# A change to a kernel

A Trainium2 kernel in raw Bass. Each change is traced through the code before it is run; then its result is given, and at the end why.

## The inputs

From the reference program:

~~~python
kernel_name = 'mk_audio_tower_d1_tok_audfeat512_r4_d92cd5'
~~~

The reference program's inputs, by name, type and shape:

~~~text
x: float32 [16, 750, 128]
L0_tok_W1: float32 [128, 512]
L0_tok_b1: float32 [512]
L0_tok_W2: float32 [512, 512]
L0_tok_b2: float32 [512]
L0_tok_W3: float32 [512, 1]
L0_tok_b3: float32 [1]
L0_attn_gamma: float32 [128]
L0_attn_beta: float32 [128]
L0_attn_wq1: float32 [512, 128]
L0_attn_wqd: float32 [512, 3]
L0_attn_wk1: float32 [512, 128]
L0_attn_wkd: float32 [512, 3]
L0_attn_wv1: float32 [512, 128]
L0_attn_wvd: float32 [512, 3]
L0_attn_wout: float32 [128, 512]
L0_ffn_gate_w: float32 [128, 16]
L0_ffn_w1: float32 [16, 128, 512]
L0_ffn_b1: float32 [16, 512]
L0_ffn_w2: float32 [16, 512, 128]
L0_ffn_b2: float32 [16, 128]
L0_ffn_sw1: float32 [128, 512]
L0_ffn_sb1: float32 [512]
L0_ffn_sw2: float32 [512, 128]
L0_ffn_sb2: float32 [128]
~~~

## The kernel

This version passes the check below. Parts that the changes do not touch are left out, as marked.

~~~python
import concourse.bass as bass
from concourse import mybir
from contextlib import ExitStack
F32 = mybir.dt.float32
F32R = mybir.dt.float32r
I32 = mybir.dt.int32
U32 = mybir.dt.uint32
BF16 = mybir.dt.bfloat16
ALU = mybir.AluOpType
ACT = mybir.ActivationFunctionType
AX_X = mybir.AxisListType.X
B, T, C = 16, 750, 128
N = T // 2
PT_ = 125
TT_, NT = T // PT_, N // PT_
D = 512
DC = D // 128
# ... lines 18 to 27 left out
def wait(eng, sem, value):
    if isinstance(value, int) and value <= 0:
        return
    eng.wait_ge(sem, value)
# ... lines 32 to 35 left out
def cap(value, most):
    return min(value, most) if isinstance(value, int) else value
def valid(m):
    return not isinstance(m, int) or 0 <= m < B
def build(nc, x, tW1, tb1, tW2, tb2, tW3, tb3, gamma, beta, wq1, wqd, wk1, wkd, wv1, wvd, wout,
          gate_w, ew1, eb1, ew2, eb2, sw1, sb1, sw2, sb2, out):
    ctx = ExitStack()
    with ctx:
        ctx.enter_context(nc.allow_non_contiguous_dma(reason="short vectors, once"))
        def sb(name, shape, dt=F32):
            return ctx.enter_context(nc.sbuf_tensor(name, shape, dt))
        mid = ctx.enter_context(ExitStack())
        def sbm(name, shape, dt=F32):
            return mid.enter_context(nc.sbuf_tensor(name, shape, dt))
        def sem(name):
            return ctx.enter_context(nc.semaphore(name))
        z_dram = nc.dram_tensor("z_scratch", (B, DC, T), F32, kind="Internal").ap()
        table = nc.dram_tensor("token_table", (TOK, ROW), F32, kind="Internal").ap()
        probs_dram = nc.dram_tensor("probs_scratch", (B, E, N), F32, kind="Internal").ap()
        table_b = table.rearrange("(b n) c -> b n c", n=N)
        bank = [ctx.enter_context(nc.psum_tensor(f"bank{i}", [128, 512], F32)) for i in range(8)]
        ident = sb("ident", [128, 128])
        gammac = sb("gammac", [128, 1])
        betac = sb("betac", [128, 1])
        sb1c = sb("sb1c", [128, DC])
        mhalf = sb("mhalf", [PT_, NT])
        probsT = sb("probsT", [128, 2 * N])
        idx = sb("idx", [PT_, E, NT], U32)
        thr = sb("thr", [128, 1], I32)
        cnt = sb("cnt", [128, 4])
        same = sb("same", [128, 128])
# ... lines 67 to 74 stand in the diff
        SW2 = sbm("SW2", [128, DC, 128])
        sb2b = sbm("sb2b", [PT_, C])
        nbias = sbm("nbias", [PT_, HEADS, N])
        grid0 = sbm("grid0", [PT_, N])
        grid1 = sbm("grid1", [PT_, N])
# ... lines 80 to 93 stand in the diff
            w3rep = sb_("w3rep", [128, DC, 32])
            b1c = sb_("b1c", [128, DC])
            b2c = sb_("b2c", [128, DC])
            b3c = sb_("b3c", [B, 1])
            wraw = sb_("wraw", [128, 3, DC, 128])
            wvtap = sb_("wvtap", [128, 3, DC, 128])
            woraw = sb_("woraw", [128, D])
            dist = sb_("dist", [PT_, N])
            zrow = sb_("zrow", [B, DC, T])
            imp = sb_("imp", [B, T])
            isum = sb_("isum", [B, 2])
            ones_t = sb_("ones_t", [B, T])
            cs = sb_("cs", [B, T + 1])
            X = sb_("X", [PT_, 2, TT_, C])
            xThl = sb_("xThl", [128, 2, 2, NE], F32R)
            h1 = sb_("h1", [128, DC, NE])
            h1hl = sb_("h1hl", [128, 2, 2, DC, NE], F32R)
            h2 = sb_("h2", [128, 2, DC, N])
            zsb = sb_("zsb", [128, 2, N])
            s_w = sem("s_tok_weights")
            s_w2 = sem("s_other_weights")
            s_wf = sem("s_first_weights")
# ... lines 116 to 121 stand in the diff
            s_prep = sem("s_scaled_weights")
            s_wt = sem("s_weights_transposed")
            s_wc = sem("s_weights_copied")
            s_x = [sem(f"s_x_loaded{u}") for u in range(2)]
            s_xp = sem("s_xT_in_psum")
            s_xt = sem("s_xT_ready")
            s_h1 = sem("s_h1_in_psum")
            s_g1 = sem("s_h1_ready")
            s_h2 = sem("s_h2_in_psum")
            s_g2 = sem("s_h2_ready")
            s_z = sem("s_z_in_psum")
            s_zc = sem("s_z_copied")
            s_zs = [sem(f"s_z_stored{u}") for u in range(2)]
            s_zl = sem("s_z_loaded")
            s_zsum = sem("s_z_steps")
# ... lines 137 to 150 stand in the diff
                for n, w in enumerate((wq1, wk1, wv1)):
                    sp.dma_start(wraw[:, n], w.rearrange("(m p) d -> p m d", p=128)).then_inc(s_w2, 16)
                for n, w in enumerate((wqd, wkd)):
                    sp.dma_start(qkd[:, n], w.rearrange("(m p) a -> p m a", p=128)).then_inc(s_w2, 16)
                sp.dma_start(vd[:], wvd.rearrange("(m p) a -> p m a", p=128)).then_inc(s_w2, 16)
                sp.dma_start(woraw[:], wout).then_inc(s_w2, 16)
                sp.dma_start(gammac[:], gamma.rearrange("(p o) -> p o", o=1)).then_inc(s_w2, 16)
                sp.dma_start(betac[:], beta.rearrange("(p o) -> p o", o=1)).then_inc(s_w2, 16)
                sp.dma_start(gate[:], gate_w).then_inc(s_w2, 16)
                sp.dma_start(SW1[:], sw1).then_inc(s_w2, 16)
                sp.dma_start(SW2[:], sw2.rearrange("(k p) n -> p k n", p=128)).then_inc(s_w2, 16)
                sp.dma_start(sb1c[:], sb1.rearrange("(m p) -> p m", p=128)).then_inc(s_w2, 16)
                sp.dma_start(sb2b[:], sb2.rearrange("(o n) -> o n", o=1).broadcast_to([PT_, C])).then_inc(s_w2, 16)
                sp.dma_start(X[:, 1], x[1].rearrange("(k p) c -> p k c", p=PT_)).then_inc(s_x[1], 16)
                with sp.Fori(0, B // 2) as i:
                    for u in range(2):
                        for half in range(2):
                            sp.wait_ge(s_zc, 4 * i + 2 * u + half + 1)
                            sp.dma_start(z_dram[2 * i + u, :, half * N:(half + 1) * N],
                                         zsb[0:128:32, half]).then_inc(s_zs[half], 16)
# ... lines 171 to 180 left out
            def _(pool):
# ... lines 182 to 184 left out
                                        pattern=[[-1, 128]], channel_multiplier=1).then_inc(s_id, 1)
                nc.gpsimd.iota(dist[:], pattern=[[-1, N]], base=N - PT_, channel_multiplier=1,
                               allow_small_or_imprecise_dtypes=True).then_inc(s_pool, 1)
                nc.gpsimd.iota(grid0[:], pattern=[[1, N]], base=0, channel_multiplier=0,
                               allow_small_or_imprecise_dtypes=True).then_inc(s_pool, 1)
                nc.gpsimd.iota(grid1[:], pattern=[[1, N]], base=1, channel_multiplier=0,
                               allow_small_or_imprecise_dtypes=True).then_inc(s_pool, 1)
                pool.wait_ge(s_pool, 4)
                nc.gpsimd.memset(grid1[:, N - 1:N], 1e30).then_inc(s_pool, 1)
                nc.gpsimd.memset(mhalf[:], -0.5).then_inc(s_pool, 1)
                nc.gpsimd.memset(ones_t[:], 1.0).then_inc(s_pool, 1)
                nc.gpsimd.memset(cs[:, 0:1], 0.0).then_inc(s_pool, 1)
                for h, slope in enumerate(slopes(HEADS)):
                    nc.gpsimd.tensor_scalar(nbias[:, h], dist[:], slope, None, ALU.mult).then_inc(s_pool, 1)
                    pool.wait_ge(s_pool, 9 + 2 * h)
                    nc.gpsimd.affine_select(out=nbias[:, h], in_=nbias[:, h], compare_op=ALU.is_ge, fill=MASKED,
                                            base=N - PT_, pattern=[[-1, N]], channel_multiplier=1).then_inc(s_pool, 1)
                pool.wait_ge(s_w2, 16 * OTHER_W)
                nc.gpsimd.tensor_scalar(qkd[:, 0], qkd[:, 0], -(DH ** -0.5), None, ALU.mult).then_inc(s_prep, 1)
                for a in range(3):
# ... lines 205 to 213 stand in the diff
                    pe.wait_ge(s_xt, 2 * g + 2)
                    for m in range(DC):
                        wait(pe, s_g1, 4 * g + m - 1)
                        for n, (a, b) in enumerate(PASSES):
                            last = nc.tensor.matmul(bank[2 + m % 2][:, :NE], W1hl[:, a, m * 128:(m + 1) * 128],
                                                    xThl[:, p, b], start=(n == 0), stop=(n == 2))
                        last.then_inc(s_h1, 1)
                def layer2(g, p, ms):
                    pe.wait_ge(s_hs, 4 * g + 4)
                    for m in ms:
                        wait(pe, s_g2, 4 * g + m - 1)
                        for k in range(DC):
                            for n, (a, b) in enumerate(PASSES):
                                last = nc.tensor.matmul(bank[4 + m % 2][:, :NE],
                                                        W2hl[:, a, k, m * 128:(m + 1) * 128], h1hl[:, p, b, k],
                                                        start=(k == 0 and n == 0), stop=(k == DC - 1 and n == 2))
                        last.then_inc(s_h2, 1)
                def layer3(g, p):
                    pe.wait_ge(s_g2, 4 * g + 4)
                    wait(pe, s_zc, g - 1)
# ... lines 234 to 242 left out
                pe.wait_ge(s_ws, 1)
                layer1(0, 0)
                pe.wait_ge(s_w3, 1)
                pe.wait_ge(s_ws, 2)
                def two_batches(i):
                    for s in range(4):
# ... lines 249 to 252 left out
                        wait(pe, s_xt, 2 * g)
# ... lines 254 to 267 left out
                for n, (src, _) in enumerate(jobs):
                    wait(pe, s_wc, n - 3)
# ... lines 270 to 278 left out
            def _(act):
                def gelu1(g, p):
                    for m in range(DC):
# ... lines 282 to 284 left out
                        nc.scalar.activation(h1[:, m], bank[2 + m % 2][:, :NE], ACT.Gelu,
                                             bias=b1c[:, m:m + 1]).then_inc(s_g1, 1)
                def gelu2(g, p, ms):
                    for m in ms:
# ... lines 289 to 291 left out
                        nc.scalar.activation(h2[:, p, m], bank[4 + m % 2][:, :N], ACT.Gelu,
                                             bias=b2c[:, m:m + 1]).then_inc(s_g2, 1)
                act.wait_ge(s_wf, 32)
                gelu1(0, 0)
                act.wait_ge(s_w, 16 * TOK_W)
# ... lines 297 to 305 left out
                act.wait_ge(s_zsum, 3)
                nc.scalar.activation(imp[:], zrow[:, 0], ACT.Sigmoid, bias=b3c[:, 0:1]).then_inc(s_sig, 1)
            @block.vector
            def _(dve):
                def split_x(g, p):
                    dve.wait_ge(s_xp, g + 1)
                    wait(dve, s_h1, 4 * g - 4)
                    nc.vector.tensor_copy(xThl[:, p, 0, :N], bank[p][:, :N]).then_inc(s_xt, 1)
                    dve.wait_ge(s_xt, 2 * g + 1)
                    nc.vector.tensor_tensor(xThl[:, p, 1, :N], bank[p][:, :N], xThl[:, p, 0, :N],
                                            ALU.subtract).then_inc(s_xt, 1)
                def split_h(g, p):
                    wait(dve, s_h2, 4 * g - 4)
                    for c in (0, 2):
                        dve.wait_ge(s_g1, 4 * g + c + 2)
                        nc.vector.tensor_copy(h1hl[:, p, 0, c:c + 2], h1[:, c:c + 2]).then_inc(s_hs, 1)
                        dve.wait_ge(s_hs, 4 * g + c + 1)
                        nc.vector.tensor_tensor(h1hl[:, p, 1, c:c + 2], h1[:, c:c + 2], h1hl[:, p, 0, c:c + 2],
                                                ALU.subtract).then_inc(s_hs, 1)
                nc.vector.memset(zsb[:, 0, 0:4], 0.0).then_inc(s_xpad, 1)
                dve.wait_ge(s_xpad, 1)
# ... lines 327 to 341 stand in the diff
                        g, p = 4 * i + s, s % 2
                        split_x(g + 1, 1 - p)
                        split_h(g + 1, 1 - p)
                        dve.wait_ge(s_z, g + 1)
                        if s < 2:
                            dve.wait_ge(s_zs[p], 16 * (2 * i))
                        else:
                            dve.wait_ge(s_zs[p], 16 * (2 * i + 1))
# ... lines 350 to 356 stand in the diff
                    dve.wait_ge(s_zsum, c)
                dve.wait_ge(s_sig, 1)
                nc.vector.tensor_scalar(imp[:], imp[:], TEMP, None, ALU.add).then_inc(s_zsum, 1)
                dve.wait_ge(s_zsum, 4)
                nc.vector.reduce_sum(isum[:, 0:1], imp[:], AX_X).then_inc(s_zsum, 1)
                dve.wait_ge(s_zsum, 5)
                nc.vector.reciprocal(isum[:, 1:2], isum[:, 0:1]).then_inc(s_zsum, 1)
                dve.wait_ge(s_zsum, 6)
                nc.vector.tensor_scalar(imp[:], imp[:], isum[:, 1:2], float(N), ALU.mult, ALU.mult).then_inc(s_zsum, 1)
                dve.wait_ge(s_zsum, 7)
                dve.wait_ge(s_pool, 8)
                nc.vector.tensor_tensor_scan(cs[:, 1:T + 1], ones_t[:], imp[:], 0.0, ALU.mult,
                                             ALU.add).then_inc(s_zsum, 1)
                dve.wait_ge(s_cp, 1)
                nc.vector.tensor_copy(csT[:].rearrange("p k b -> p (k b)"), bank[4][:PT_, :2 * TT_ * B])
        with ExitStack() as two:
            def sb_(name, shape, dt=F32):
                return two.enter_context(nc.sbuf_tensor(name, shape, dt))
            def sem(name):
                return two.enter_context(nc.semaphore(name))
# ... lines 377 to 382 stand in the diff
            X2 = sb_("X2", [PT_, 2, TT_, C])
            csb = sb_("csb", [PT_, 2 * TT_])
            cellmax = sb_("cellmax", [PT_, N])
            overlap = sb_("overlap", [PT_, 2, N])
            Wt = sb_("Wt", [PT_, TT_, N])
            lnstat = sb_("lnstat", [PT_, NT, 6])
            lnmv = sb_("lnmv", [PT_, NT, 2])
            lnve = sb_("lnve", [PT_, NT])
            lnr = sb_("lnr", [PT_, NT])
            gstat = sb_("gstat", [PT_, NT, 6])
            gmv = sb_("gmv", [PT_, NT, 2])
            gve = sb_("gve", [PT_, NT])
# ... lines 395 to 401 stand in the diff
            V = sb_("V", [PT_, 2, NT, D])
            P = sb_("P", [PT_, 4, 2 * N])
            nmax = sb_("nmax", [PT_, 4, NT])
            psum_ = sb_("psum_", [PT_, 4, NT])
            prec = sb_("prec", [PT_, 4, NT])
            PT = sb_("PT", [PT_, 4, 2 * N])
            OT = sb_("OT", [128, DC, N])
            row = sb_("row", [PT_, NT, ROW])
            tT = sb_("tT", [128, N])
            lg = sb_("lg", [PT_, NT, E])
            lmax = sb_("lmax", [PT_, NT])
            lsum = sb_("lsum", [PT_, NT])
            lrec = sb_("lrec", [PT_, NT])
            pTs = sb_("pTs", [E, N])
            bS, bT, bO = (bank[0], bank[1]), (bank[2], bank[3]), bank[4]
            G0, G1, G2 = bank[5], bank[6], bank[7]
            s_x2 = [sem(f"s_x2_loaded{u}") for u in range(2)]
            s_csb = sem("s_cs_of_batch")
            s_cm = sem("s_cellmax_ready")
            s_ov = sem("s_overlap_ready")
            s_wt = sem("s_pool_weights_ready")
            s_ein = sem("s_pooled_in_psum")
            s_lnd = sem("s_ln_dve_steps")
# ... lines 425 to 430 stand in the diff
            s_t1 = sem("s_tap1_ready")
            s_qk = sem("s_qk_ready")
            s_vp = sem("s_v_in_psum")
            s_v = sem("s_v_ready")
            s_sp = sem("s_scores_in_psum")
            s_s = sem("s_scores_ready")
            s_ex = sem("s_exp_ready")
            s_rc = sem("s_recip_ready")
            s_pn = sem("s_probs_normalised")
            s_tp = sem("s_probs_transposed_in_psum")
            s_pt0 = sem("s_probsT0_ready")
            s_pt1 = sem("s_probsT1_ready")
            s_pv = sem("s_pv_in_psum")
            s_o = sem("s_attended_ready")
            s_wo = sem("s_projected_in_psum")
            s_g = sem("s_residual_and_gate_steps")
            s_gp = sem("s_gate_ln_rsqrt_steps")
            s_ttp = sem("s_tT_in_psum")
            s_tt = sem("s_tT_ready")
            s_lp = sem("s_logits_in_psum")
# ... lines 451 to 472 left out
            def _(sp):
                def body(b, u):
# ... lines 475 to 486 left out
                    if valid(m):
                        sp.wait_ge(s_tt, m + 1)
                        sp.dma_start(tTall[:, bass.ds(m * N, N)], tT[:]).then_inc(s_tts, 16)
# ... lines 490 to 499 left out
            def _(pe):
                def scores(b, h):
                    c, r = h // 2, DH * (h % 2)
                    pe.wait_ge(s_qk, 8 * b + 2 * c + 2)
                    for unit, tiles in enumerate(((2,), (0, 1))):
# ... lines 505 to 511 left out
                def transpose_probs(b, h):
# ... lines 513 to 521 left out
                    for at, (i, j) in enumerate(((1, 1), (2, 1), (2, 2))):
# ... lines 523 to 526 left out
                def attend(b, c, u):
                    pe.wait_ge(s_pt0, 8 * b + 2 * c + 2)
                    pe.wait_ge(s_pt1, 8 * b + 2 * c + 2)
                    pe.wait_ge(s_v, 3 * b + 3)
                    wait(pe, s_o, 4 * b + c)
                    for j, at in enumerate((0, N, 2 * N - PT_)):
                        for h in (2 * c, 2 * c + 1):
                            r, w = DH * (h % 2), N - j * PT_
                            last = nc.tensor.matmul(bO[r:r + DH, j * PT_:N], V[:, u, j, h * DH:(h + 1) * DH],
                                                    PT[:, h % 4, at:at + w], start=(j == 0), stop=(j == NT - 1))
                    last.then_inc(s_pv, 1)
                def project_qk(m, c, u):
                    pe.wait_ge(s_xt, m + 1)
                    for n, g in enumerate((G0, G1)):
                        if n == 0 and c > 0:
                            wait(pe, s_v, 3 * m + c)
                        elif n == 0:
                            wait(pe, s_qk, 8 * m - 1)
                        else:
                            wait(pe, s_qk, 8 * m + 2 * c)
                            if c == 0:
# ... lines 548 to 560 stand in the diff
                    pe.wait_ge(s_x2[u], (m - u) * 8 + 16)
                    wait(pe, s_xt, m)
                    wait(pe, s_tt, m - 3)
                    for t in range(NT):
                        for k in range(TT_):
                            last = nc.tensor.matmul(G2[:PT_, t * C:(t + 1) * C], Wt[:, k, t * PT_:(t + 1) * PT_],
                                                    X2[:, u, k], start=(k == 0), stop=(k == TT_ - 1))
                    last.then_inc(s_ein, 1)
                def transpose_tokens(src, done):
                    for t in range(NT):
                        last = nc.tensor.transpose(G2[:, t * PT_:(t + 1) * PT_], src[:, t, 0:C], ident[:PT_, :PT_])
                    last.then_inc(done, 1)
                def body(b, u):
                    v_ = 1 - u
                    for h in range(HEADS):
                        if valid(b):
                            scores(b, h)
                        if h < 2 and valid(b - 1):
                            transpose_probs(b - 1, HEADS - 2 + h)
                        if h >= 2 and valid(b):
                            transpose_probs(b, h - 2)
# ... lines 582 to 589 left out
                        if h == 1 and valid(b - 2):
                            m = b - 2
                            pe.wait_ge(s_qk, cap(8 * b + 8, 8 * B))
# ... lines 593 to 595 left out
                                                           ident[:PT_, :PT_])
                            last.then_inc(s_pp, 1)
                        if h in (0, 2) and valid(b - 1):
                            attend(b - 1, 2 + h // 2, v_)
                        if h in (4, 6) and valid(b):
                            attend(b, h // 2 - 2, u)
                        if h == 3 and valid(b - 1):
                            m = b - 1
                            pe.wait_ge(s_o, 4 * m + 4)
                            pe.wait_ge(s_lnd, cap((2 * LN + 1) * (b + 2) + 1, (2 * LN + 1) * B))
                            for t in range(NT):
                                for c in range(DC):
                                    last = nc.tensor.matmul(G2[:PT_, t * C:(t + 1) * C],
                                                            OT[:, c, t * PT_:(t + 1) * PT_], WOT[:, c],
                                                            start=(c == 0), stop=(c == DC - 1))
                            last.then_inc(s_wo, 1)
                        if h == 4 and valid(b + 2):
                            m = b + 2
                            pe.wait_ge(s_lnd, (2 * LN + 1) * (m + 1))
                            wait(pe, s_g, (LN + 1) * (m - 3) + 1)
                            transpose_tokens(n2, s_xtp)
                        if h == 6 and valid(b - 1):
                            m = b - 1
                            pe.wait_ge(s_g, (LN + 1) * (m + 1))
                            pe.wait_ge(s_xt, cap(b + 3, B))
                            transpose_tokens(row, s_ttp)
                        if h == 7 and valid(b - 1):
                            m = b - 1
                            pe.wait_ge(s_tt, m + 1)
                            pe.wait_ge(s_qk, cap(8 * (b + 1) + 6, 8 * B))
                            wait(pe, s_pc, cap(m, B))
                            for t in range(NT):
# ... lines 628 to 633 stand in the diff
                def body(b, u):
                    for h in range(HEADS):
                        if valid(b):
                            n = 8 * b + h
                            for q, i in enumerate(ORDER):
                                w = (i + 1) * PT_
                                act.wait_ge(s_s, 3 * n + q + 1)
                                nc.scalar.activation(P[:, h % 4, SEG[q]:SEG[q] + w], P[:, h % 4, SEG[q]:SEG[q] + w],
                                                     ACT.Exp, bias=nmax[:, h % 4, q:q + 1], scale=-1.0,
                                                     accum_out=psum_[:, h % 4, q:q + 1]).then_inc(s_ex, 1)
                        m = b if h >= 2 else b - 1
                        if valid(m):
                            n, hh = 8 * m + (h - 2) % 8, (h - 2) % 4
                            act.wait_ge(s_tp, 2 * n + 2)
                            wait(act, s_pv, 4 * m + ((h - 2) % 8) // 2 - 1)
                            nc.scalar.copy(PT[:, hh, N:2 * N], bT[1][:PT_, :N]).then_inc(s_pt1, 1)
                        m, c = (b, 3) if h == 0 else (b + 1, h // 2 - 1)
                        if h % 2 == 0 and valid(m):
                            for q in range(2):
                                n = 8 * m + 2 * c + q
                                act.wait_ge(s_qkp, n + 1)
                                wait(act, s_t1, n - 1)
                                nc.scalar.activation(tap0[:, q], (G0, G1)[q][:, 0:N], ACT.Copy,
                                                     scale=qkd[:, q, c, 0:1]).then_inc(s_t0, 1)
                        m, c = (b, h // 2 - 2) if h >= 4 else (b - 1, h // 2 + 2)
                        if h % 2 == 0 and valid(m):
                            act.wait_ge(s_pv, 4 * m + c + 1)
                            wait(act, s_wo, m)
                            nc.scalar.copy(OT[:, c], bO[:, :N]).then_inc(s_o, 1)
                        if h >= 2 and valid(b + 3):
                            m, k = b + 3, h - 2
                            act.wait_ge(s_ov, 6 * m + k + 1)
                            wait(act, s_ein, m)
                            nc.scalar.activation(Wt[:, k], overlap[:, k % 2], ACT.Relu).then_inc(s_wt, 1)
                        if h in (3, 5, 7) and valid(b + 1):
                            m, t = b + 1, (h - 3) // 2
                            act.wait_ge(s_vp, 3 * m + t + 1)
                            wait(act, s_pv, 4 * (m - 1))
                            nc.scalar.copy(V[:, 1 - u, t], G0[:PT_, :]).then_inc(s_v, 1)
# ... lines 673 to 681 stand in the diff
                            wait(act, s_tts, 16 * m)
                            wait(act, s_lp, m)
                            nc.scalar.copy(tT[:], G2[:, :N]).then_inc(s_tt, 1)
                        if h == 7 and valid(b - 1):
                            m = b - 1
                            act.wait_ge(s_lm, 2 * m + 2)
                            nc.scalar.activation(lg[:], lg[:], ACT.Exp).then_inc(s_le, 1)
# ... lines 689 to 695 stand in the diff
                    pool.wait_ge(sem_, n + 1)
                    nc.gpsimd.tensor_tensor(r[:], ve[:], mhalf[:], ALU.pow).then_inc(sem_, 1)
                def body(b, u):
                    for h in range(HEADS):
                        if valid(b + 2):
                            m, base = b + 2, (2 * LN + 1) * (b + 2)
                            if h == 1:
                                rsqrt(lnve, lnr, lnmv, s_lnp, 4 * m, s_lnd, base + 7)
                            if h == 2:
                                rsqrt(lnve, lnr, lnmv, s_lnp, 4 * m + 2, s_lnd, base + LN + 7)
                        if h == 4 and valid(b - 1):
                            m = b - 1
                            rsqrt(gve, gr, gmv, s_gp, 2 * m, s_g, (LN + 1) * m + 7)
                bodies(pool, body)
            @block.vector
            def _(dve):
                def ln_stats(src, stat, mv, s, n):
                    for t in range(NT):
                        nc.vector.bn_stats(stat[:, t], src(t)).then_inc(s, 1)
                    for t in range(NT):
                        wait_apart(dve, s, n + t + 1, s_on[0])
                        nc.vector.bn_aggr(mv[:, t], stat[:, t]).then_inc(s, 1)
                def ln_apply(dst, src, mv, r, s):
                    for t in range(NT):
                        nc.vector.tensor_scalar(dst[:, t, 0:C], src(t), mv[:, t, 0:1], r[:, t:t + 1],
                                                ALU.subtract, ALU.mult).then_inc(s, 1)
                def body(b, u):
                    for h in range(HEADS):
                        m = b if h else b - 1
                        if valid(m):
# ... lines 726 to 729 left out
                            for q, i in enumerate(ORDER):
# ... lines 731 to 733 left out
                        if valid(b):
                            n = 8 * b + h
                            wait(dve, s_tp, 2 * (n - 3))
                            for q, i in enumerate(ORDER):
# ... lines 738 to 740 left out
                                nc.vector.tensor_tensor_reduce(
                                    out=P[:, h % 4, SEG[q]:SEG[q] + w], in0=bS[min(q, 1)][:PT_, at:at + w],
                                    in1=nbias[:, h, (2 - i) * PT_:N], scale=1.0, scalar=MASKED, op0=ALU.add,
# ... lines 744 to 761 left out
                        if h % 2 == 0 and valid(m):
                            for q in range(2):
                                n = 8 * m + 2 * c + q
                                ps = (G0, G1)[q]
# ... lines 766 to 768 left out
                                                               op0=ALU.mult, op1=ALU.add).then_inc(s_t1, 1)
                                dve.wait_ge(s_t1, n + 1)
                                wait(dve, s_sp, 16 * (m - 1) + 4 * c + 4)
                                nc.vector.scalar_tensor_tensor(out=QK[:, q, c], in0=ps[:, 2:N + 2],
                                                               scalar=qkd[:, q, c, 2:3], in1=tap1[:, q],
                                                               op0=ALU.mult, op1=ALU.add).then_inc(s_qk, 1)
                        if h == 1 and valid(b + 2):
                            m, base = b + 2, (2 * LN + 1) * (b + 2)
                            dve.wait_ge(s_ein, m + 1)
                            nc.vector.tensor_copy(Hall[:, m], G2[:PT_, :NT * C].rearrange("p (t c) -> p t c", c=C)
                                                  ).then_inc(s_lnd, 1)
                            wait_apart(dve, s_lnd, base + 1, s_on[0])
                            ln_stats(lambda t: Hall[:, m, t], lnstat, lnmv, s_lnd, base + 1)
                        if h == 2 and valid(b + 2):
                            m, base = b + 2, (2 * LN + 1) * (b + 2)
                            dve.wait_ge(s_lnp, 4 * m + 2)
                            ln_apply(n1, lambda t: Hall[:, m, t], lnmv, lnr, s_lnd)
                            dve.wait_ge(s_lnd, base + LN + 1)
                            ln_stats(lambda t: n1[:, t], lnstat, lnmv, s_lnd, base + LN + 1)
                        if h == 3 and valid(b + 2):
                            m, base = b + 2, (2 * LN + 1) * (b + 2)
# ... lines 790 to 795 stand in the diff
                            wait(dve, s_ps, 16 * m)
                            nc.vector.tensor_copy(pTs[:], G1[:E, :N]).then_inc(s_pc, 1)
                        if h == 1 and valid(b + 3):
                            m = b + 3
                            wait(dve, s_wt, 6 * m)
                            nc.vector.tensor_copy(csb[:], csT[:, :, m]).then_inc(s_csb, 1)
                        if h == 3 and valid(b - 1):
                            m, base = b - 1, (LN + 1) * (b - 1)
                            dve.wait_ge(s_wo, m + 1)
                            nc.vector.tensor_tensor(Hall[:, m], Hall[:, m],
                                                    G2[:PT_, :NT * C].rearrange("p (t c) -> p t c", c=C),
                                                    ALU.add).then_inc(s_g, 1)
                            wait_apart(dve, s_g, base + 1, s_on[0])
                            ln_stats(lambda t: Hall[:, m, t], gstat, gmv, s_g, base + 1)
                        if h == 5 and valid(b - 1):
                            m = b - 1
                            dve.wait_ge(s_gp, 2 * m + 2)
                            wait(dve, s_tab, 16 * m)
                            wait(dve, s_ttp, m)
                            wait(dve, s_pp, m)
                            ln_apply(row, lambda t: Hall[:, m, t], gmv, gr, s_g)
                        if h == 7 and valid(b - 1):
# ... lines 818 to 822 left out
                            nc.vector.tensor_tensor(lg[:], G1[:PT_, :NT * E].rearrange("p (t e) -> p t e", e=E),
                                                    lmax[:, :, None].broadcast_to([PT_, NT, E]),
                                                    ALU.subtract).then_inc(s_lm, 1)
                        if h >= 2 and valid(b + 3):
# ... lines 827 to 833 left out
                            nc.vector.scalar_tensor_tensor(out=overlap[:, k % 2], in0=grid1[:], scalar=csb[:, k:k + 1],
                                                           in1=cellmax[:], op0=ALU.min,
                                                           op1=ALU.subtract).then_inc(s_ov, 1)
                bodies(dve, body)
        with ExitStack() as three:
            def sb_(name, shape, dt=F32):
                return three.enter_context(nc.sbuf_tensor(name, shape, dt))
            def sem(name):
                return three.enter_context(nc.semaphore(name))
# ... lines 843 to 877 left out
            def _(pe):
# ... lines 879 to 882 left out
                with pe.Fori(0, B // 2) as i:
                    for u in range(2):
                        b = 2 * i + u
                        for m in range(DC):
# ... lines 887 to 892 left out
                            nc.tensor.matmul(bank[m % 2][:, :N], SW1[:, m * 128:(m + 1) * 128],
                                             tTall[:, bass.ds(b * N, N)], start=True, stop=True).then_inc(s_h, 1)
# ... lines 895 to 905 left out
            def _(act):
                with act.Fori(0, B // 2) as i:
                    for u in range(2):
                        b = 2 * i + u
                        for m in range(DC):
# ... lines 911 to 913 left out
                            nc.scalar.activation(hS[:, u, m], bank[m % 2][:, :N], ACT.Gelu_apprx_tanh,
                                                 bias=sb1c[:, m:m + 1]).then_inc(s_hr, 1)
# ... lines 916 to 957 left out
        with ExitStack() as lst:
            def sb_(name, shape, dt=F32):
                return lst.enter_context(nc.sbuf_tensor(name, shape, dt))
            def sem(name):
                return lst.enter_context(nc.semaphore(name))
# ... lines 963 to 1056 left out
            def _(dve):
# ... lines 1058 to 1068 left out
                nc.vector.tensor_tensor(room[:, 1:2], room[:, 0:1], bank[5][:, 1:2], ALU.subtract).then_inc(s_sel, 1)
# ... lines 1070 to 1118 left out
        with ExitStack() as four:
            def sb_(name, shape, dt=F32):
                return four.enter_context(nc.sbuf_tensor(name, shape, dt))
            def sem(name):
                return four.enter_context(nc.semaphore(name))
            RING = 4
            EW1 = sb_("EW1", [128, 2, D])
# ... lines 1126 to 1134 left out
            s_w = [sem(f"s_expert_weights{u}") for u in range(2)]
# ... lines 1136 to 1149 left out
            def _(sp):
                def load(e, u):
                    sp.dma_start(EW1[:, u], ew1[e]).then_inc(s_w[u], 16)
                    sp.dma_start(EW2[:, u], ew2[e].rearrange("(k p) n -> p k n", p=128)).then_inc(s_w[u], 16)
                    sp.dma_start(EB1[:, u], eb1[e].rearrange("(m p) -> p m", p=128)).then_inc(s_w[u], 16)
                    sp.dma_start(EB2[:, u], eb2[e].rearrange("(o n) -> o n", o=1).broadcast_to([PT_, C])
                                 ).then_inc(s_w[u], 16)
# ... lines 1157 to 1188 left out
            def _(pe):
# ... lines 1190 to 1197 left out
                with pe.Fori(0, E // RING) as i:
                    for r in range(RING):
                        e, u = RING * i + r, r % 2
                        pe.wait_ge(s_w[u], 16 * 4 * (2 * i + r // 2 + 1))
# ... lines 1202 to 1216 left out
            def _(act):
                with act.Fori(0, E // RING) as i:
                    for r in range(RING):
                        e, u = RING * i + r, r % 2
                        for m in range(DC):
                            act.wait_ge(s_h, 4 * e + m + 1)
                            nc.scalar.activation(hE[:, u, m], bank[m % 2][:, :N], ACT.Gelu_apprx_tanh,
                                                 bias=EB1[:, u, m:m + 1]).then_inc(s_hr, 1)
# ... lines 1225 to 1259 left out
def kernel(**inputs):
# ... lines 1261 to 1270 left out
    for i, (shape, dtype) in enumerate(_OUTS):
# ... lines 1272 to 1277 left out
~~~

## The check

Each version is built for the chip and then run in the instruction-level simulator with its race detector on. The run must end, and the outputs must be finite and agree with the reference within bounds. A version can fail by a data race, a semaphore race, a deadlock, NaN or inf, wrong values, a read of memory that it has not written, or a refusal by the build. The simulator fills memory that was never written with NaN and refuses most reads of bytes that still belong to an earlier tile.

## Change 1, to the kernel above

~~~diff
--- before.py
+++ after.py
@@ -67,8 +67,8 @@
         before = sb("before", [128, 128])
         qkd = sbm("qkd", [128, 2, DC, 3])
         vd = sbm("vd", [128, DC, 3])
-        WQKT = sbm("WQKT", [128, 2, D])
-        WVT = sbm("WVT", [128, 3, D])
+        WQKT = sbm("WQKT", [128, 2, 2, D], F32R)
+        WVT = sbm("WVT", [128, 2, 3, D], F32R)
         WOT = sbm("WOT", [128, DC, 128])
         gate = sbm("gate", [128, E])
         SW1 = sbm("SW1", [128, D])
@@ -80,14 +80,15 @@
         csT = sbm("csT", [PT_, 2 * TT_, B])
         Hall = sbm("Hall", [PT_, B, NT, C])
         tTall = sbm("tTall", [128, TOK])
+        PASSES = ((0, 0), (0, 1), (1, 0))
         out_rows = out.rearrange("b n c -> (b n) c")
         with ExitStack() as one:
             def sb_(name, shape, dt=F32):
                 return one.enter_context(nc.sbuf_tensor(name, shape, dt))
             def sem(name):
                 return one.enter_context(nc.semaphore(name))
-            W1 = sb_("W1", [128, D])
-            W2 = sb_("W2", [128, DC, D])
+            W1 = tTall[:, 0:D]
+            W2 = tTall[:, D:D + DC * D].rearrange("p (k n) -> p k n", n=D)
             W1hl = sb_("W1hl", [128, 2, D], F32R)
             W2hl = sb_("W2hl", [128, 2, DC, D], F32R)
             w3c = sb_("w3c", [128, DC])
@@ -116,6 +117,7 @@
             s_ws = sem("s_weights_split")
             s_xpad = sem("s_xT_padded")
             s_hs = sem("s_h1_split")
+            s_high = sem("s_weights_high_part")
             s_pool = sem("s_pool_consts")
             s_id = sem("s_identity")
             s_w3 = sem("s_w3_replicated")
@@ -137,14 +139,13 @@
             s_sig = sem("s_sigmoid_ready")
             s_cp = sem("s_cs_in_psum")
             block = one.enter_context(nc.Block())
-            PASSES = ((0, 0), (0, 1), (1, 0))
             TOK_W, OTHER_W = 4, 14
             @block.sync
             def _(sp):
                 sp.dma_start(X[:, 0], x[0].rearrange("(k p) c -> p k c", p=PT_)).then_inc(s_x[0], 16)
-                sp.dma_start(W1[:], tW1).then_inc(s_wf, 16)
+                sp.dma_start(W1, tW1).then_inc(s_wf, 16)
                 sp.dma_start(b1c[:], tb1.rearrange("(m p) -> p m", p=128)).then_inc(s_wf, 16)
-                sp.dma_start(W2[:], tW2.rearrange("(k p) n -> p k n", p=128)).then_inc(s_w, 16)
+                sp.dma_start(W2, tW2.rearrange("(k p) n -> p k n", p=128)).then_inc(s_w, 16)
                 sp.dma_start(b2c[:], tb2.rearrange("(m p) -> p m", p=128)).then_inc(s_w, 16)
                 sp.dma_start(w3c[:], tW3.rearrange("(m p) o -> p (m o)", p=128)).then_inc(s_w, 16)
                 sp.dma_start(b3c[:], tb3.rearrange("(o n) -> o n", o=1).broadcast_to([B, 1])).then_inc(s_w, 16)
@@ -205,9 +206,9 @@
                     for m in range(DC):
                         nc.gpsimd.tensor_scalar(wvtap[:, a, m], wraw[:, 2, m], vd[:, m, a:a + 1], None,
                                                 ALU.mult).then_inc(s_prep, 1)
-            jobs = [(wraw[:, n, m], WQKT[:, n, m * 128:(m + 1) * 128]) for n in range(2) for m in range(DC)]
-            jobs += [(wvtap[:, a, m], WVT[:, a, m * 128:(m + 1) * 128]) for a in range(3) for m in range(DC)]
-            jobs += [(woraw[:, m * 128:(m + 1) * 128], WOT[:, m]) for m in range(DC)]
+            split_jobs = [(wraw[:, n, m], WQKT[:, :, n, m * 128:(m + 1) * 128]) for n in range(2) for m in range(DC)]
+            split_jobs += [(wvtap[:, a, m], WVT[:, :, a, m * 128:(m + 1) * 128]) for a in range(3) for m in range(DC)]
+            jobs = split_jobs + [(woraw[:, m * 128:(m + 1) * 128], WOT[:, m]) for m in range(DC)]
             @block.tensor
             def _(pe):
                 def layer1(g, p):
@@ -327,15 +328,15 @@
                 nc.vector.tensor_copy(xThl[:, :, :, N], zsb[:, 0, 0:4].rearrange("p (a b) -> p a b", a=2)
                                       ).then_inc(s_xpad, 1)
                 dve.wait_ge(s_wf, 32)
-                nc.vector.tensor_copy(W1hl[:, 0], W1[:]).then_inc(s_xpad, 1)
+                nc.vector.tensor_copy(W1hl[:, 0], W1).then_inc(s_xpad, 1)
                 dve.wait_ge(s_xpad, 3)
-                nc.vector.tensor_tensor(W1hl[:, 1], W1[:], W1hl[:, 0], ALU.subtract).then_inc(s_ws, 1)
+                nc.vector.tensor_tensor(W1hl[:, 1], W1, W1hl[:, 0], ALU.subtract).then_inc(s_ws, 1)
                 split_x(0, 0)
                 dve.wait_ge(s_w, 16 * TOK_W)
                 nc.vector.tensor_copy(w3rep[:], w3c[:, :, None].broadcast_to([128, DC, 32])).then_inc(s_w3, 1)
-                nc.vector.tensor_copy(W2hl[:, 0], W2[:]).then_inc(s_xpad, 1)
+                nc.vector.tensor_copy(W2hl[:, 0], W2).then_inc(s_xpad, 1)
                 dve.wait_ge(s_xpad, 4)
-                nc.vector.tensor_tensor(W2hl[:, 1], W2[:], W2hl[:, 0], ALU.subtract).then_inc(s_ws, 1)
+                nc.vector.tensor_tensor(W2hl[:, 1], W2, W2hl[:, 0], ALU.subtract).then_inc(s_ws, 1)
                 split_h(0, 0)
                 with dve.Fori(0, B // 2) as i:
                     for s in range(4):
@@ -350,7 +351,13 @@
                         nc.vector.tensor_copy(zsb[:, p], bank[6 + p][:, :N]).then_inc(s_zc, 1)
                 for n, (_, dst) in enumerate(jobs):
                     dve.wait_ge(s_wt, n + 1)
-                    nc.vector.tensor_copy(dst, bank[n % 4][:, 0:128]).then_inc(s_wc, 1)
+                    if n < len(split_jobs):
+                        nc.vector.tensor_copy(dst[:, 0], bank[n % 4][:, 0:128]).then_inc(s_high, 1)
+                        dve.wait_ge(s_high, n + 1)
+                        nc.vector.tensor_tensor(dst[:, 1], bank[n % 4][:, 0:128], dst[:, 0],
+                                                ALU.subtract).then_inc(s_wc, 1)
+                    else:
+                        nc.vector.tensor_copy(dst, bank[n % 4][:, 0:128]).then_inc(s_wc, 1)
                 dve.wait_ge(s_zl, 16)
                 for c in range(1, DC):
                     nc.vector.tensor_tensor(zrow[:, 0], zrow[:, 0], zrow[:, c], ALU.add).then_inc(s_zsum, 1)
@@ -377,6 +384,7 @@
             FIRST, LAST = -3, B + 1
             LOOP0, LOOP1 = 3, 13
             XPAD = N + 2
+            XE = XPAD + 1
             SEG = (0, N, N + PT_)
             ORDER = (2, 0, 1)
             LN = 9
@@ -395,7 +403,9 @@
             gr = sb_("gr", [PT_, NT])
             n1 = sb_("n1", [PT_, NT, C])
             n2 = sb_("n2", [PT_, NT, C])
-            xnT = sb_("xnT", [128, 2, XPAD + 1])
+            xnT = sb_("xnT", [128, N])
+            xnThl = sb_("xnThl", [128, 2, 2, XE], F32R)
+            xzero = sb_("xzero", [128, 2, 2, 2])
             tap0 = sb_("tap0", [128, 2, N])
             tap1 = sb_("tap1", [128, 2, N])
             QK = sb_("QK", [128, 2, DC, N])
@@ -425,6 +435,7 @@
             s_lnp = sem("s_ln_rsqrt_steps")
             s_xtp = sem("s_xnT_in_psum")
             s_xt = sem("s_xnT_ready")
+            s_xh = sem("s_xnT_steps")
             s_pad = sem("s_xnT_padded")
             s_qkp = sem("s_qk_in_psum")
             s_t0 = sem("s_tap0_ready")
@@ -548,13 +559,17 @@
                                 wait(pe, s_pc, m - 2)
                             if c == 3:
                                 wait(pe, s_lm, 2 * (m - 1))
-                        nc.tensor.matmul(g[:, :XPAD], WQKT[:, n, c * 128:(c + 1) * 128], xnT[:, u, :XPAD],
-                                         start=True, stop=True).then_inc(s_qkp, 1)
+                        for n_, (a, x_) in enumerate(PASSES):
+                            last = nc.tensor.matmul(g[:, :XE], WQKT[:, a, n, c * 128:(c + 1) * 128], xnThl[:, u, x_],
+                                                    start=(n_ == 0), stop=(n_ == 2))
+                        last.then_inc(s_qkp, 1)
                 def project_v(m, t, u):
                     pe.wait_ge(s_qk, 8 * m + 2 * t + 1)
                     for a in range(3):
-                        last = nc.tensor.matmul(G0[:PT_, :], xnT[:, u, t * PT_ + a:(t + 1) * PT_ + a], WVT[:, a],
-                                                start=(a == 0), stop=(a == 2))
+                        for n_, (x_, w_) in enumerate(PASSES):
+                            last = nc.tensor.matmul(G0[:PT_, :], xnThl[:, u, x_, t * PT_ + a:(t + 1) * PT_ + a],
+                                                    WVT[:, w_, a], start=(a == 0 and n_ == 0),
+                                                    stop=(a == 2 and n_ == 2))
                     last.then_inc(s_vp, 1)
                 def pool_tokens(m, u):
                     pe.wait_ge(s_wt, 6 * m + 6)
@@ -628,6 +643,7 @@
                                 last = nc.tensor.matmul(G1[:PT_, t * E:(t + 1) * E], tT[:, t * PT_:(t + 1) * PT_],
                                                         gate[:], start=True, stop=True)
                             last.then_inc(s_lp, 1)
+                pe.wait_ge(s_pad, 3)
                 bodies(pe, body)
             @block.scalar
             def _(act):
@@ -673,9 +689,11 @@
                         if h == 4 and valid(b + 2):
                             m = b + 2
                             act.wait_ge(s_xtp, m + 1)
-                            act.wait_ge(s_pad, 1)
-                            nc.scalar.activation(xnT[:, u, 2:XPAD], G2[:, :N], ACT.Identity, bias=betac[:, 0:1],
-                                                 scale=gammac[:, 0:1]).then_inc(s_xt, 1)
+                            wait(act, s_xt, m)
+                            nc.scalar.activation(xnT[:], G2[:, :N], ACT.Identity, bias=betac[:, 0:1],
+                                                 scale=gammac[:, 0:1]).then_inc(s_xh, 1)
+                            nc.scalar.activation(xnThl[:, u, 0, 2:XPAD], G2[:, :N], ACT.Identity,
+                                                 bias=betac[:, 0:1], scale=gammac[:, 0:1]).then_inc(s_xh, 1)
                         if h == 6 and valid(b - 1):
                             m = b - 1
                             act.wait_ge(s_ttp, m + 1)
@@ -689,7 +707,10 @@
                 bodies(act, body)
             @block.gpsimd
             def _(pool):
-                nc.gpsimd.memset(xnT[:, :, 0:2], 0.0).then_inc(s_pad, 1)
+                nc.gpsimd.memset(xzero[:], 0.0).then_inc(s_pad, 1)
+                pool.wait_ge(s_pad, 1)
+                nc.gpsimd.tensor_copy(xnThl[:, :, :, 0:2], xzero[:]).then_inc(s_pad, 1)
+                nc.gpsimd.tensor_copy(xnThl[:, :, :, XPAD], xzero[:, :, :, 0]).then_inc(s_pad, 1)
                 def rsqrt(ve, r, mv, sem_, n, dve_sem, dve_n):
                     wait_apart(pool, dve_sem, dve_n, s_on[1])
                     nc.gpsimd.tensor_scalar(ve[:], mv[:, :, 1], EPS, None, ALU.add).then_inc(sem_, 1)
@@ -790,6 +811,11 @@
                             dve.wait_ge(s_lnp, 4 * m + 4)
                             wait(dve, s_xtp, m)
                             ln_apply(n2, lambda t: n1[:, t], lnmv, lnr, s_lnd)
+                        if h == 4 and valid(b + 2):
+                            m = b + 2
+                            dve.wait_ge(s_xh, 2 * m + 2)
+                            nc.vector.tensor_tensor(xnThl[:, u, 1, 2:XPAD], xnT[:], xnThl[:, u, 0, 2:XPAD],
+                                                    ALU.subtract).then_inc(s_xt, 1)
                         if h == 1 and valid(b - 2):
                             m = b - 2
                             dve.wait_ge(s_pp, m + 1)
~~~

### Trace

1. Hunks in order.
 - WQKT becomes [128,2,2,D] F32R and WVT [128,2,3,D] F32R.
 - PASSES moves up. W1 and W2 become views of tTall columns 0:512 and 512:2560.
 - s_high is added, and the W1/W2 DMAs lose `[:]`.
 - `split_jobs` / `jobs` slice the new axis.
 - W1 and W2 reads are renamed.
 - Weight evacuation writes a high copy and then a subtract (s_high, s_wc).
 - XE = N+3 = 378. xnT becomes [128,N]; xnThl [128,2,2,378] F32R and xzero are added, with semaphore s_xh.
 - project_qk runs 3 passes into G0/G1, and project_v runs 9 matmuls into G0.
 - PE waits `s_pad, 3` before its bodies.
 - ACT at h==4 makes two writes and increments s_xh.
 - Pool builds the padding.
 - DVE at h==4 waits s_xh, subtracts and increments s_xt.

2. Views on tTall. D + DC*D = 512 + 2048 = 2560 columns, and Hall and tTall hold 16 batches of 375, so 6000 columns exist. W1 and W2 are written by the two sp DMAs, and DVE waits `s_wf, 32` and `s_w, 16 * TOK_W` before reading. tTall is next written in the second stage by `tTall[:, bass.ds(m * N, N)]`, which belongs to a later Block. No overlap in time appears.

3. Space. In the first stage WQKT grows 4096 B and WVT 6144 B, 10240 in all; W1 and W2 gave back 2048 + 8192 = 10240. The net is zero. In the second stage the growth is 10240 + 6048 (xnThl) + 32 (xzero) - 1524 (xnT from 3024 to 1500) = 14796 B. The large tensors visible there (Hall 24576, tTall 24000, nbias 12000, V, P, PT, QK about 12000 each, WVT 12288, Wt 9000 and the rest) come to roughly 190 KB, against about 208 KiB usable in the Trainium skill's page on SBUF. The gap is above 5 KiB.

4. Weight evacuation. For n=0, DVE waits s_wt 1, copies, increments s_high to 1, waits s_high 1, subtracts, and increments s_wc. For n=19 (the last of 8+12 split jobs) s_high reaches 20. For n=20..23 the plain branch raises s_wc directly. PE's `wait(pe, s_wc, n - 3)` still gets one increment per job, raised only after the second read of the bank. Does DVE take two PSUM inputs in the subtract? No: dst is SBUF. This closes.

5. Padding. Pool's memset brings s_pad to 1, then two copies bring it to 3; columns 0:2 and 377 of all four planes are covered, and 2:377 is written by ACT (plane 0) and DVE (plane 1). The matmul reads all 378 columns, every one owned. PE waits s_pad 3 first. The count 378 is even, as was NE on the old F32R path. The skill does not say whether a 125-column F32R stationary operand is restricted; no printed line refuses it.

6. Is xnThl[:, u] overwritten while PE still reads it? At body b, h==4, ACT writes for m=b+2. ACT waits `s_xtp, m + 1`, and PE issues that transpose after batch b's projections (the last project_qk, c=3, belongs to h==0; project_v to the preceding body). Matmuls complete in program order on the Trainium skill's TensorE page, so those reads are done. DVE follows through s_xh. xnT itself is single: ACT waits `s_xt, m`, raised by DVE after it read m-1. That closes the reuse question.

7. The new dependency direction: DVE now waits for ACT at h==4. Does ACT reach its h==4 writes without something DVE issues later? Take b = -2, h = 4, so m = 0 for the normalised tokens.
 DVE order inside h==4: the new block `dve.wait_ge(s_xh, 2 * m + 2)` stands before `if h == 1 and valid(b - 2)` and well before the final `if h >= 2 and valid(b + 3)`, which writes `overlap[:, k % 2]` and increments s_ov.
 ACT order inside h==4: `if h >= 2 and valid(b + 3)` comes first, with `m, k = b + 3, h - 2` and `act.wait_ge(s_ov, 6 * m + k + 1)`; only afterwards comes `if h == 4 and valid(b + 2)` with the s_xh increments.

8. Numbers at b=-2, h=4. ACT: m = 1, k = 2, so it waits s_ov >= 6 + 3 = 9. DVE's supply: batch 0's six overlaps during b=-3 (h=2..7) give 6; then h=2 and h=3 of b=-2 give 8. The ninth belongs to DVE's h==4 overlap block. The opening of that DVE block is left out, but it increments s_ov once per h at the block's own indentation, over six values of h, against six per batch demanded by ACT; so k advances with h and the ninth cannot be earlier.
 DVE stands at s_xh >= 2, whose only sources are ACT's two activations behind the s_ov wait. DVE waits for ACT, ACT waits for DVE's later instruction.

9. Could another producer break this? s_ov is incremented in the DVE code printed; no other printed line touches it. s_xh has only ACT's two increments. Both queues are strict FIFO in the Trainium skill, so neither can skip its wait. Was the old code free of it? Before, ACT raised s_xt itself and DVE had no h==4 wait on it, so DVE went on to the overlap and ACT was released. The cycle is new.

10. Earlier trip b=-3: m=-1 fails valid, so the new block is skipped on both engines; the stall first appears at b=-2.

11. Weighing. Buffers, counts and padding hold as traced; a refusal over F32R operands is possible but rests on no printed line. The crossed wait between s_xh and s_ov is met on every schedule in the second body. The forecast is a deadlock.

Verdict before the run: it deadlocks (chance of passing: 4 in 100).

### Result

The version deadlocked.

~~~text
DeadlockException: Deadlock detected!
simulate(): machine quiescent with 18 timeline(s) still parked — deadlock:
  core 0 I-1581: parked on SemWait { wait: SyncWait { sync_type: semaphore, id: 135, ant_name: Some("s_pooled_in_psum"), wait_mode: sem_ge_imm, wait_value: Some(2), wait_reg: None }, receive_overhead_ns: 0 }
  core 0 I-1742: parked on SemWait { wait: SyncWait { sync_type: semaphore, id: 134, ant_name: Some("s_pool_weights_ready"), wait_mode: sem_ge_imm, wait_value: Some(12), wait_reg: None }, receive_overhead_ns: 12 }
  core 0 I-4263: parked on SemWait { wait: SyncWait { sync_type: semaphore, id: 133, ant_name: Some("s_overlap_ready"), wait_mode: sem_ge_imm, wait_value: Some(9), wait_reg: None }, receive_overhead_ns: 4 }
  core 0 I-5747: parked on SemWait { wait: SyncWait { sync_type: semaphore, id: 136, ant_name: Some("s_ln_dve_steps"), wait_mode: sem_ge_imm, wait_value: Some(26), wait_reg: None }, receive_overhead_ns: 35 }
[cut]
~~~

## Trying a fix

Steps 7 and 8 found it: I-4263, parked on `s_overlap_ready` 9, is ACT's `s_ov` wait; the cut message omits DVE's park. DVE must issue that h == 4 overlap before waiting on `s_xh`, so the subtract belongs after it; ACT's order stays.

~~~diff
--- before.py
+++ after.py
@@ -812,9 +812,4 @@
                             wait(dve, s_xtp, m)
                             ln_apply(n2, lambda t: n1[:, t], lnmv, lnr, s_lnd)
-                        if h == 4 and valid(b + 2):
-                            m = b + 2
-                            dve.wait_ge(s_xh, 2 * m + 2)
-                            nc.vector.tensor_tensor(xnThl[:, u, 1, 2:XPAD], xnT[:], xnThl[:, u, 0, 2:XPAD],
-                                                    ALU.subtract).then_inc(s_xt, 1)
                         if h == 1 and valid(b - 2):
                             m = b - 2
@@ -861,4 +856,9 @@
                                                            in1=cellmax[:], op0=ALU.min,
                                                            op1=ALU.subtract).then_inc(s_ov, 1)
+                        if h == 4 and valid(b + 2):
+                            m = b + 2
+                            dve.wait_ge(s_xh, 2 * m + 2)
+                            nc.vector.tensor_tensor(xnThl[:, u, 1, 2:XPAD], xnT[:], xnThl[:, u, 0, 2:XPAD],
+                                                    ALU.subtract).then_inc(s_xt, 1)
                 bodies(dve, body)
         with ExitStack() as three:
~~~

The ninth overlap now precedes DVE's wait on `s_xh`, so ACT can finish its `Wt` copy and both activations. The subtract still precedes the uses of `s_xt` at PE's h == 6 and in the next body, and no count or buffer changes. The remaining risk is a second crossed wait in left-out lines, or a race or a wrong value in the split operands that the deadlock hid. Neither shows in the printed lines, so a pass is likely. Chance of passing: 86 in 100.

The patched version passed the check.

The pass confirms that DVE's subtract, placed behind the h == 4 overlap, ends the stall, and that the stall hid no second fault the check could find; the patched version was not run on a chip. It cures the fault without adding a wait. The three-pass split stays whole; only the subtract's earlier place in DVE's queue is given up. DVE's h == 5 slot would also come after that overlap.

## Why change 1 failed

Two in-order engines deadlock when each waits for an instruction that stands behind the other's wait. The rule comes from the order of the code and from the Trainium skill's TensorE page, which makes ACT and DVE strict FIFO; by that rule a chip would hang too (not run). Before the change ACT raised `s_xt` itself, so DVE did not wait for these ACT writes ahead of its h == 4 overlap.

The trace in hindsight. The forecast was right, by the real cause. Steps 7 and 8 decided it, and the pass of the patched version, in which only the subtract's place changed, bears them out.

Step 8 is false: "The opening of that DVE block is left out"; `if h >= 2 and valid(b + 3):` is printed, and lines after it are missing. Step 9 is false: "no other printed line touches it"; ACT waits on `s_ov`, though no other printed line increments it.

Step 5's "as was NE" and step 6's place of the PE projections rested on left-out lines. The runs settle step 11's doubt: the build accepted the F32R operands and the space.

To carry over. When a change splits one engine's step into a two-engine handoff compare where each new wait and its increment stand, in both queues, against every other handoff that links those engines.
